# A change to a kernel

A Trainium2 kernel in raw Bass. Each change is traced through the code before it is run; then its result is given, and at the end why.

## The inputs

From the reference program:

~~~python
kernel_name = 'mk_decoder_postln_d1_seqx_r8_ee6d6b'
~~~

The reference program's inputs, by name, type and shape:

~~~text
x: float32 [2, 512, 128]
ctx_1024: float32 [2, 154, 128]
L0_attn_Wq: float32 [128, 128]
L0_attn_Wk: float32 [128, 128]
L0_attn_Wv: float32 [128, 128]
L0_attn_Wf: float32 [128, 16]
L0_attn_Wbet: float32 [128, 16]
L0_attn_Wo: float32 [128, 128]
L0_attn_delta: float32 [16]
L0_attn_lamb_params: float32 [128]
L0_attn_norm_weight: float32 [128]
L0_attn_gate_w1: float32 [128, 8]
L0_attn_gate_w2: float32 [8, 128]
L0_xattn_Wq: float32 [128, 128]
L0_xattn_bq: float32 [128]
L0_xattn_Wk: float32 [128, 128]
L0_xattn_bk: float32 [128]
L0_xattn_Wv: float32 [128, 128]
L0_xattn_bv: float32 [128]
L0_xattn_Wo: float32 [128, 128]
L0_xattn_bo: float32 [128]
L0_ffn_keys: float32 [16, 128]
L0_ffn_w1: float32 [16, 512, 128]
L0_ffn_b1: float32 [16, 512]
L0_ffn_w2: float32 [16, 128, 512]
L0_ffn_b2: float32 [16, 128]
L0_ffn_rw: float32 [16, 128]
L0_ffn_rb: float32 [16]
~~~

## The kernel

This version passes the check below. Parts that the changes do not touch are left out, as marked.

~~~python
from contextlib import ExitStack
import concourse.bass as bass
from concourse import mybir
F32 = mybir.dt.float32
F32R = mybir.dt.float32r
U32 = mybir.dt.uint32
ALU = mybir.AluOpType
ACT = mybir.ActivationFunctionType
AX = mybir.AxisListType
P = 128
B, S, D = 2, 512, 128
H, DH = 16, 8
TB = S // P
# ... lines 14 to 18 left out
CR = C - P
NQ = H // 4
E, F = 16, 512
FC = F // P
TOPK = 4
NB = S * TOPK // P + E - 1
GROUP = 4
# ... lines 26 to 32 stand in the diff
NORM_EPS = 1e-5
SM_SCALE = DH ** -0.5
LNEXP = "natural_log_exp_and_others"
GELU_SET = "gelu_and_others"
# ... lines 37 to 41 left out
def decoder_layer(nc, xTok, xT, ctxT, wqkv, wsmall, gw2, wo, cols, rowsb, xw, keysrw, b2, wT, consts, xg, yt, out):
    ctx = ExitStack()
    with ctx:
        def sb(name, shape, dt=F32):
            return ctx.enter_context(nc.sbuf_tensor(name, shape, dt))
        def sem(name):
            return ctx.enter_context(nc.semaphore(name))
        def f(ap):
            return ap.bitcast(F32)
# ... lines 51 to 57 stand in the diff
        gw2_sb = sb("gw2_sb", [DH, D])
        wo_sb = sb("wo_sb", [P, D])
        cols_sb = sb("cols_sb", [P, 3 + 2 * NQ])
        rows_sb = sb("rows_sb", [P, 3 * D + E])
# ... lines 62 to 64 left out
        const_sb = sb("const_sb", [P, 2 * P + DH * P + NQ * 4 + E + P + TB + NB + TB * TOPK])
# ... lines 66 to 87 left out
        KS = sb("KS", [P, B, NQ, 4, C], F32R)
        Kr = sb("Kr", [P, B, NQ, 4, 32], F32R)
        Vm = sb("Vm", [P, B, H, 32])
        Vr = sb("Vr", [P, B, NQ, 4, 32])
        nmx = sb("nmx", [P, TB, P])
# ... lines 93 to 101 stand in the diff
        Akv = sb("Akv", [P, DH, S])
        M = sb("M", [P, DH, DH + 1, G])
        U = Akk[:].rearrange("p k (j g) -> p k j g", g=G)
        tmp = sb("tmp", [P, 24 * G])
        zeros = tmp[:, 0:512]
        rpiv = sb("rpiv", [P, G])
        xsol = sb("xsol", [P, S])
        og = sb("og", [P, S])
        osq = sb("osq", [P, S])
        orr = sb("orr", [P, S])
        attn = osq
        res = sb("res", [P, TB, D])
        stats = sb("stats", [P, TB, 6])
# ... lines 115 to 117 left out
        x1 = og[:].rearrange("p (t d) -> p t d", t=TB)
        x1T = xsol
        QS = sb("QS", [P, NQ, S], F32R)
        Pt = sb("Pt", [P, 4, S])
        mh = Pt[:, 0, :].bitcast(F32R)
        prob = [Pt[:, r, :] for r in range(4)] + [og[:], osq[:], orr[:], xsol[:]]
        shared = sb("shared", [P, TB * TOPK * XC])
        Osb = shared[:, 0:NQ * S].rearrange("p (q s) -> p q s", q=NQ)
        xrows = shared[:].rearrange("p (r t c) -> p r t c", r=TOPK, t=TB)
# ... lines 127 to 129 left out
        x2 = sb("x2", [P, B, TB, D])
        acc = x2
        x2T = sb("x2T", [P, S])
# ... lines 133 to 136 left out
        idx4 = sb("idx4", [P, TB, TOPK])
        w4s = sb("w4s", [P, B, TB, TOPK])
        wsum = sb("wsum", [P, TB])
        oneh = sb("oneh", [P, TB * TOPK, E])
        gates = sb("gates", [P, B * TB, E])
# ... lines 142 to 144 left out
        blocks = sb("blocks", [P, E])
        blocks_to = sb("blocks_to", [P, E])
        slot_of = sb("slot_of", [P, TB, E])
        slots_f = sb("slots_f", [P, TB * TOPK])
# ... lines 149 to 155 stand in the diff
        hT = flat_hid[:, 0:2 * F].rearrange("p (k c s) -> p k c s", k=2, c=FC)
        ytok = flat_hid[:, 2 * F:2 * F + TB * TOPK * D].rearrange("p (t r d) -> p t r d", t=TB, r=TOPK)
        xgT = flat_hid[:, 2 * F + TB * TOPK * D:2 * F + TB * TOPK * D + 2 * P].rearrange("p (k s) -> p k s", k=2)
        ysb = flat_hid[:, 2 * F + TB * TOPK * D + 2 * P:].rearrange("p (k d) -> p k d", k=YSLOTS)
        fin = x_sb
        scratch = Pt[:].rearrange("p r s -> p (r s)")
        kx = scratch[:, 0:NQ * B * C].rearrange("p (q n) -> p q n", q=NQ)
        vx = scratch[:, NQ * B * C:NQ * B * C + 2 * B * D].rearrange("p (k b n) -> p k b n", k=2, b=B)
        kE = scratch[:, 4 * S - E:]
        scratch = shared[:, 0:NQ * S]
        kxS = scratch[:, 0:NQ * B * C].bitcast(F32R).rearrange("p (q n) -> p q n", q=NQ)
        ctxR = scratch[:, NQ * B * C:NQ * B * C + B * 4 * 32].rearrange("p (b a n) -> p b a n", b=B, a=4)
        softtmp = scratch[:, 4 * S - D:]
# ... lines 169 to 171 left out
        rep_ready rep_used eliminated zeros_ready kk_ready tr_ready m_ready solved qsT_ready okv_ready oT_ready og_ready
        ogsq_ready ogms_ready ogr_ready attn_ready attny_ready stats_ready rstd_ready x1_ready x1T_ready x1T_sb
        xq_ready qh_ready ql_ready ms_ready mx_ready nmx_ready nm_ready mh_ready qm_ready sc_ready p_ready pv_done
        ox_sb xt_ready on_ready onT_ready onT_sb xy_ready x2_ready x2T_ready x2T_sb lg_ready xsq_ready
# ... lines 176 to 186 stand in the diff
                 ("rep", 5), ("rep", 6)]
        FRONT = (FIRST + [("rep", 7), ("tr", 0), ("tr", 1), ("rep", 8), ("tr", 2), ("rep", 9), ("tr", 3), ("rep", 10),
                          ("tr", 4), ("rep", 11), ("rep", 12)],
# ... lines 190 to 199 left out
        def front_bank(b, item):
            return FRONT[b].index(item) % 4
        def front_read(item, b):
            if isinstance(item, tuple):
                kind, n = item
                return ("rep_used", NR * b + n + 1) if kind == "rep" else ("m_ready", state_read(b, n))
# ... lines 206 to 217 stand in the diff
        @block.sync
        def _(sp):
            for n, (dst, src) in enumerate((
                    (wqkv_sb[:], wqkv), (xT_sb[:, 0], xT[:, 0]), (wsmall_sb[:], wsmall), (cols_sb[:], cols),
                    (const_sb[:, 0:2 * P], consts[:, 0:2 * P]), (gw2_sb[:], gw2), (rows_sb[:, 0:D], rowsb[0]),
                    (ctxT_sb[:], ctxT), (xT_sb[:, 1], xT[:, 1]), (const_sb[:, 2 * P:], consts[:, 2 * P:]),
                    (x_sb[:], xTok), (wo_sb[:], wo))):
                sp.dma_start(dst, src).then_inc(s["ld_x" if n < N_X else "ld_first" if n < N_FIRST else "ld_attn"], 16)
            for dst, src in ((rows_sb[:, D:2 * D], rowsb[1]), (rows_sb[:, 2 * D:3 * D], rowsb[2]),
                             (rows_sb[:, 3 * D:], rowsb[3]), (xw_sb, xw), (keysrw_sb, keysrw), (b2_sb, b2)):
                sp.dma_start(dst[:], src).then_inc(s["ld_late"], 16)
            sp.wait_ge(s["fill_ready"], 1)
            for b in range(B):
                sp.dma_start(xg[b].rearrange("(n p) c -> p n c", p=P), bc(fill[:], 1, NB)).then_inc(s["xg_filled"], 16)
            def weights(b, i):
                n = NB * b + i
# ... lines 234 to 240 stand in the diff
                if k >= XSLOTS:
                    last = NB * ((k - XSLOTS) // NG) + min(GROUP * ((k - XSLOTS) % NG + 1), NB) - 1
                    for slot, count in enumerate(y_scatters(last)):
                        if count:
                            sp.wait_ge(y_out[slot], 16 * count)
                n0, n1 = GROUP * g, min(GROUP * (g + 1), NB)
                sp.dma_start(xgs[:, k % XSLOTS, 0:n1 - n0, :],
                             xg[b][n0 * P:n1 * P].rearrange("(n p) c -> p n c", p=P)).then_inc(xg_in[k % XSLOTS], 16)
            def token_rows(b):
                for slot, count in enumerate(y_scatters(NB * (b + 1) - 1)):
# ... lines 251 to 258 stand in the diff
                sp.wait_ge(s["expert_ready"], b + 1)
# ... lines 260 to 272 stand in the diff
                sp.wait_ge(s["fin_ready"], TB * (b + 1))
                sp.dma_start(out[:, b], fin[:, b]).then_inc(s["out_done"], 16)
            sp.wait_ge(s["out_done"], 16 * B)
        @block.tensor
        def _(pe):
            mm = nc.tensor.matmul
            def inc(ins, name):
                ins.then_inc(s[name], 1)
            def keep_warm(bank, n):
                for _ in range(n):
                    mm(PS[:, bank, :], ident, xT_sb[:, 0, :], start=True, stop=True)
            def front(b, item):
                n = FRONT[b].index(item)
# ... lines 286 to 290 left out
                elif b:
                    name, value = front_read(FRONT[b - 1][bank::4][-1], b - 1)
                    pe.wait_ge(s[name], value)
                xt = xT_sb[:, b, :]
                o = PS[:, bank, :]
                if item == "q":
                    for t in range(TB):
                        last = mm(o[:, t * P:(t + 1) * P], xt[:, t * P:(t + 1) * P], wq, start=True, stop=True)
                    inc(last, "q_ready")
                elif item == "k":
                    inc(mm(o, wqkv_sb[:, 1, :], xt, start=True, stop=True), "k_ready")
                elif item == "zb":
                    inc(mm(o, wfb[:, 1, :], xt, start=True, stop=True), "zb_ready")
                elif item == "zf":
                    inc(mm(o, wfb[:, 0, :], xt, start=True, stop=True), "zf_ready")
                elif item == "ksum":
                    pe.wait_ge(s["ksq_ready"], b + 1)
                    inc(mm(o, headones, sq, start=True, stop=True), "ksum_ready")
                elif item == "gh":
                    inc(mm(o[0:DH, :], gw1, xt, start=True, stop=True), "gh_ready")
                elif item == "g2":
                    pe.wait_ge(s["ghc_ready"], b + 1)
                    inc(mm(o, gw2_sb[:], gateh, start=True, stop=True), "g2_ready")
                elif item[0] == "rep":
# ... lines 315 to 317 left out
                    inc(mm(o, wrep[:, 0, n, :] if n < NK else wrep[:, 1, n - NK, :], xt, start=True, stop=True),
# ... lines 319 to 325 left out
            def solutions(b):
# ... lines 327 to 330 left out
            def head_outputs(b, js):
                for j in js:
                    pe.wait_ge(s["okv_ready"], DH * b + j + 1)
                    last = mm(PS[:, 5, :], sel[:, j, :], Akv[:, j, :], start=(j == 0), stop=(j == DH - 1))
# ... lines 335 to 339 left out
            def attn_projection(b):
# ... lines 341 to 345 left out
            def x1_transposes(b):
# ... lines 347 to 350 left out
            def cross_queries(b):
# ... lines 352 to 372 left out
            def scores(b, i):
# ... lines 374 to 399 left out
            def head_rows(b):
# ... lines 401 to 413 left out
            def cross_projection(b):
                pe.wait_ge(s["onT_sb"], b + 1)
                for t in range(TB):
                    last = mm(PS[:, 5, t * P:(t + 1) * P], OnT[:, t * P:(t + 1) * P], xwo, start=True, stop=True)
                inc(last, "xy_ready")
            def x2_transposes(b):
                pe.wait_ge(s["x2_ready"], TB * (b + 1))
                for t in range(TB):
                    last = nc.tensor.transpose(PS[:, 6, t * P:(t + 1) * P], x2[:, b, t, :], ident)
                inc(last, "x2T_ready")
            def logits(b):
                pe.wait_ge(s["rc_ready"], 1)
                pe.wait_ge(s["x2T_sb"], b + 1)
                for t in range(TB):
                    last = mm(PS[:, 7, t * E:(t + 1) * E], x2T[:, t * P:(t + 1) * P], rcomb[:], start=True, stop=True)
                inc(last, "lg_ready")
            def prefixes(b):
# ... lines 431 to 433 left out
                for t in range(TB):
                    mm(counts, onesq[:], mask[:, t, :], start=(t == 0), stop=(t == TB - 1))
                mm(PS[:, 7, 0:TB * E], before_me, chosen, start=True, stop=False)
                for t in range(1, TB):
                    last = mm(PS[:, 7, t * E:TB * E], onesq[:], chosen[:, 0:(TB - t) * E], start=False, stop=(t == TB - 1))
# ... lines 439 to 444 left out
            def bias_rows(b):
                pe.wait_ge(s["gT_sb"], b + 1)
                for t in range(TB):
                    last = mm(PS[:, 5, t * P:(t + 1) * P], gatesT[:, t * P:(t + 1) * P], b2_sb[:], start=True, stop=True)
                inc(last, "acc_in_ready")
            def setup():
# ... lines 451 to 453 left out
                inc(mm(PS[:, 4, 0:E], onesq[:], keysq[:], start=True, stop=True), "key_ready")
                pe.wait_ge(s["ctxR_ready"], 1)
                for b in range(B):
                    mm(PS[:, 5, b * D:(b + 1) * D], ctxT_sb[:, b, 0:P], xwv, start=True, stop=True)
                    last = mm(PS[:, 5, (B + b) * D:(B + b + 1) * D], ctxR[:, b, :, :].rearrange("p a n -> p (a n)"),
                              xwv, start=True, stop=True)
                inc(last, "vx_ready")
                for qd in range(NQ):
                    if qd >= 2:
                        pe.wait_ge(s["kx_sb"], qd - 1)
                    inc(mm(PS[0:96, 6 + qd % 2, 0:B * C], w3[:, 1, qd, :, :].rearrange("p r n -> p (r n)"),
# ... lines 465 to 467 left out
            def transpose_rows(n):
                b, i = divmod(n, NB)
                k = NG * b + i // GROUP
                if i % GROUP == 0:
                    pe.wait_ge(xg_in[k % XSLOTS], 16 * (k // XSLOTS + 1))
                if n:
                    pe.wait_ge(s["xgT_sb"], n)
                inc(nc.tensor.transpose(PS[:, XT_BANK, 0:P], xgs[:, k % XSLOTS, i % GROUP, 0:D], ident), "xgT_ready")
            def up(n):
                pe.wait_ge(s["xgT_sb"], n + 1)
                pe.wait_ge(w_in[n % WSLOTS], 16 * (n // WSLOTS + 1))
# ... lines 479 to 485 stand in the diff
                pe.wait_ge(s["gelu_ready"], n + 1)
# ... lines 487 to 493 stand in the diff
                for i in range(2):
                    transpose_rows(NB * b + i)
                up(NB * b)
# ... lines 497 to 504 left out
            for _ in range(3):
                mm(PS[:, 7, :], zeros[:, 0:P], zeros, start=True, stop=True)
# ... lines 507 to 525 left out
            solutions(0)
# ... lines 527 to 531 left out
            attn_projection(0)
            front(1, ("rep", 6))
            x1_transposes(0)
            cross_queries(0)
# ... lines 536 to 548 left out
            scores(0, 0)
            scores(0, 1)
# ... lines 551 to 570 left out
            parts = {"gates0": lambda b: gate_work(0), "solutions": solutions,
# ... lines 572 to 590 left out
        def _(act):
            A = nc.scalar.activation
            count = {}
            def step(ins, name="act_chain"):
                ins.then_inc(s[name], 1)
                count[name] = count.get(name, 0) + 1
                act.wait_ge(s[name], count[name])
            def copy(dst, src, name):
                step(nc.scalar.copy(dst, src), name)
            def norm_tables(norm):
                nc.scalar.preload_act_table_set(LNEXP)
                norm(1)
# ... lines 603 to 608 left out
            def front(b):
# ... lines 610 to 612 left out
                if b:
                    act.wait_ge(s["kv_ready"], DH * b)
                    nc.scalar.copy(kbeta, bank["k"]).then_inc(s["kcp_ready"], 1)
# ... lines 616 to 619 left out
                if b:
                    nc.scalar.copy(qtok, bank["q"]).then_inc(s["qcp_ready"], 1)
# ... lines 622 to 624 left out
                step(A(fgt[:], bank["zf"], ACT.Sigmoid, bias=delta_col), "f_ready")
                act.wait_ge(s["gh_ready"], b + 1)
                copy(gateh, bank["gh"][0:DH, :], "ghc_ready")
                act.wait_ge(s["g2_ready"], b + 1)
                step(A(gateT[:, b, :], bank["g2"], ACT.Sigmoid), "gate_ready")
                nc.scalar.preload_act_table_set(LNEXP)
            def states(b):
                act.wait_ge(s["m_zero"], 1)
                for m in range(NM):
                    d, entries, i0, i1 = state_copy(m)
                    act.wait_ge(s["tr_ready"], NK * b + d + 1)
                    copy(entries, PS[:, front_bank(b, ("tr", d)), :].rearrange("p (g i) -> p i g", i=DH)[:, i0:i1, :],
# ... lines 637 to 640 left out
            def head_norms(b):
                act.wait_ge(s["ogms_ready"], b + 1)
                rsqrt(orr[:], PS[:, 6, :], "ogr_ready", scale=1.0 / DH, eps=NORM_EPS)
# ... lines 644 to 646 left out
            def x1_columns(b):
                act.wait_ge(s["x1T_ready"], b + 1)
                copy(x1T[:], PS[:, 4, :], "x1T_sb")
            def cross_queries(b):
                for n, qd in enumerate((1, 2, 3, 0)):
                    act.wait_ge(s["xq_ready"], NQ * b + n + 1)
                    step(A(QS[0:96, qd, :], PS[0:96, 4 + qd, :], ACT.Identity, bias=cols_sb[0:96, 3 + qd:4 + qd]),
                         "qh_ready")
            def maxima(b):
                act.wait_ge(s["nm_ready"], b + 1)
                act.wait_ge(s["v_ready"], B)
                copy(mh[96:P, :], PS[96:P, 4, :], "mh_ready")
# ... lines 659 to 663 left out
            def norm_columns(b):
                act.wait_ge(s["onT_ready"], b + 1)
                copy(OnT[:], PS[:, 4, :], "onT_sb")
            def token_squares(b):
                act.wait_ge(s["x2_ready"], TB * (b + 1))
# ... lines 669 to 677 stand in the diff
            def top_weights(b):
                act.wait_ge(s["w4_diff"], b + 1)
                step(A(w4s[:, b], w4s[:, b], ACT.Exp), "w4_ready")
            def gate_columns(b):
                act.wait_ge(s["gT_ready"], b + 1)
                copy(gatesT, PS[0:E, 4, :], "gT_sb")
            def rows_column(n):
                act.wait_ge(s["xgT_ready"], n + 1)
                if n >= 2:
                    act.wait_ge(s["h_ready"], n - 1)
                copy(xgT[:, n % 2, :], PS[:, XT_BANK, 0:P], "xgT_sb")
            def gelus(n):
                act.wait_ge(s["h_ready"], n + 1)
                if n >= 2:
# ... lines 692 to 698 stand in the diff
                if n >= YSLOTS:
                    act.wait_ge(y_out[n % YSLOTS], 16 * (n // YSLOTS))
                copy(ysb[:, n % YSLOTS, :], PS[:, Y_BANK, 0:D], "ysb_ready")
            def begin(b):
                rows_column(NB * b)
                rows_column(NB * b + 1)
                gelus(NB * b)
                rows_column(NB * b + 2)
# ... lines 707 to 713 stand in the diff
            nc.scalar.preload_act_table_set(LNEXP)
            act.wait_ge(s["pool_set"], 1)
            act.wait_ge(s["ld_first"], 16 * (N_FIRST - N_X))
# ... lines 717 to 720 left out
            step(A(softtmp, softtmp, ACT.Ln, bias=1.0), "lamb_ln")
# ... lines 722 to 726 left out
            copy(kE, PS[:, 4, 0:E], "kE_sb")
            act.wait_ge(s["vx_ready"], 1)
            copy(vx.rearrange("p k b n -> p (k b n)"), PS[:, 5, :], "vx_sb")
            for qd in range(NQ):
                act.wait_ge(s["kx_ready"], qd + 1)
                step(A(kx[0:96, qd, :], PS[0:96, 6 + qd % 2, 0:B * C], ACT.Identity,
                       bias=cols_sb[0:96, 3 + NQ + qd:4 + NQ + qd]), "kx_sb")
            front(1)
            act.wait_ge(s["kxS_ready"], 1)
            for b in range(B):
                for qd in range(NQ):
                    for a in range(4):
                        A(KS[:, b, qd, a, :], f(kxS[:, qd, b * C:(b + 1) * C]), ACT.Copy,
                          scale=hmask[:, qd, a:a + 1]).then_inc(s["act_chain"], 1)
                        count["act_chain"] += 1
                act.wait_ge(s["act_chain"], count["act_chain"])
                copy(Kr[:, b, :, :, 0:CR].rearrange("p q a n -> p (q a) n"),
# ... lines 744 to 746 left out
            head_norms(0)
            layer_rstd(1)
            x1_columns(0)
            cross_queries(0)
            states(1)
            maxima(0)
            for i in range(20):
                exps(0, i)
            norm_columns(0)
# ... lines 756 to 774 stand in the diff
                     "x2_transposes": second_columns, "weigh": top_weights, "gates1": gate_columns}
            i = 0
            for stage in SCHEDULE:
                if stage == "begin":
                    begin(0)
                elif stage == "step":
                    ffn_step(0, i)
                    i += 1
                elif stage in parts:
                    parts[stage](1)
# ... lines 785 to 791 stand in the diff
        @block.gpsimd
        def _(pool):
            Gp = nc.gpsimd
            count = {}
            def step(ins, name="pool_chain"):
                ins.then_inc(s[name], 1)
                count[name] = count.get(name, 0) + 1
                pool.wait_ge(s[name], count[name])
            Gp.memset(fill[:, 0:D], 0.0)
            step(Gp.memset(fill[:, D:].bitcast(U32), UNUSED), "fill_ready")
            Gp.memset(epst[:, 0:1], L2_EPS)
            step(Gp.memset(epst[:, 1:2], NORM_EPS), "pool_set")
            pool.wait_ge(s["ld_first"], 16 * (N_FIRST - N_X))
            step(Gp.tensor_copy(wrep[:, 1, :, :].rearrange("p j (h i) -> p j h i", h=H),
                                bc(wqkv_sb[:, 2, :].rearrange("p (h j) -> p j h", h=H), 3, DH)), "wrepv_ready")
            Gp.memset(onesq[:], 1.0)
            Gp.memset(f(Kr[:]), 0.0)
            Gp.memset(Vr[:], 0.0)
            Gp.memset(nmx[:], 0.0)
            Gp.memset(Vm[:], 0.0)
            step(Gp.memset(M[:], 0.0), "m_zero")
            step(Gp.memset(ctxR, 0.0))
            pool.wait_ge(s["ld_attn"], 16 * (N_ATTN - N_FIRST))
            step(Gp.tensor_copy(ctxR[:, :, :, 0:CR], bc(ctxT_sb[:, :, P:C], 2, 4)), "ctxR_ready")
            pool.wait_ge(s["lamb_ln"], 1)
            step(Gp.tensor_scalar(lamb[:], lamb_row, 0.0, LAMBDA_LOWER, ALU.max, ALU.add))
            step(Gp.tensor_tensor(lamb[:], lamb[:], softtmp, ALU.add), "lamb_ready")
            pool.wait_ge(s["ld_late"], 16 * N_LATE)
            for k in range(2):
                last = Gp.tensor_copy(w3[:, k], bc(xw_sb[:, k, :].rearrange("p (q n) -> p q n", q=NQ), 2, 3))
# ... lines 822 to 824 left out
            step(Gp.tensor_scalar(rcomb[:], keysrw_sb[:, 0, :], 2.0, None, ALU.mult))
            step(Gp.tensor_tensor(rcomb[:], rcomb[:], keysrw_sb[:, 1, :], ALU.add), "rc_ready")
            pool.wait_ge(s["kE_sb"], 1)
            step(Gp.tensor_tensor(cE[:], rb_row, kE, ALU.subtract), "cE_ready")
            pool.wait_ge(s["kx_sb"], NQ)
            step(Gp.tensor_copy(kxS[0:96], kx[0:96]))
            step(Gp.memset(f(kxS[96:P]), 1.0))
            step(Gp.tensor_tensor(kxS[32:64], kx[32:64], f(kxS[32:64]), ALU.subtract), "kxS_ready")
            pool.wait_ge(s["vx_sb"], 1)
            for b in range(B):
                step(Gp.tensor_tensor(Vm[:, b, :, 0:DH], vx[:, 0, b, :].rearrange("p (h k) -> p h k", h=H),
                                      bv_row.rearrange("p (h k) -> p h k", h=H), ALU.add))
                step(Gp.memset(Vm[:, b, :, DH:DH + 1], 1.0))
                for a in range(4):
                    rows = slice(32 * a, 32 * a + CR)
                    step(Gp.tensor_tensor(
                        Vr[rows, b, :, a, 0:DH],
                        vx[rows, 1, b, :].rearrange("p (q a k) -> p q a k", q=NQ, a=4)[:, :, a, :],
                        bv_row[rows, :].rearrange("p (q a k) -> p q a k", q=NQ, a=4)[:, :, a, :], ALU.add))
                    last = Gp.memset(Vr[rows, b, :, a, DH:DH + 1], 1.0)
# ... lines 845 to 850 stand in the diff
                    Gp.indirect_dma_start(
                        xg[b], bass.IndirectOffsetOnAxis(slots[:, t * TOPK + r:t * TOPK + r + 1], 0),
                        xrows[:, r, t, :], None, bounds_check=NB * P - 1, oob_is_err=False).then_inc(s["xg_done"], 16)
            def scatter_y(b, i):
                n, k = NB * b + i, NG * b + i // GROUP
                pool.wait_ge(s["ysb_ready"], n + 1)
                Gp.indirect_dma_start(
# ... lines 858 to 874 stand in the diff
                        scatter_rows(1, range(TOPK * q, TOPK * (q + 1)))
                        scatter_y(0, done + q)
                    done += TB
                elif stage == "step" and not routed:
# ... lines 879 to 885 left out
        def _(dve):
            V = nc.vector
            count = {}
            def step(ins, name="dve_chain"):
                ins.then_inc(s[name], 1)
                count[name] = count.get(name, 0) + 1
                dve.wait_ge(s[name], count[name])
            def emit(ins, name="dve_chain"):
                ins.then_inc(s[name], 1)
                count[name] = count.get(name, 0) + 1
            def tt(o, a, c, op, name="dve_chain"):
                step(V.tensor_tensor(o, a, c, op), name)
            def flat(ap):
                return ap.rearrange("p t d -> p (t d)")
# ... lines 900 to 905 stand in the diff
            def normalise(dst, signal, src=res):
                dve.wait_ge(s["rstd_ready"], count["stats_ready"])
                for t in range(TB):
                    (step if t == TB - 1 else emit)(
                        V.tensor_scalar(dst[:, t, :], src[:, t, :], mv[:, t, 0:1], rstd[:, t:t + 1],
                                        ALU.subtract, ALU.mult), signal)
            def key_vectors(b):
                dve.wait_ge(s["qsq_ready"], b + 1)
                step(V.tensor_reduce(qss[:], qsq.rearrange("p (g i) -> p g i", i=DH), AX.X, ALU.add), "qss_ready")
                dve.wait_ge(s["kcp_ready"], b + 1)
                dve.wait_ge(s["kinv_ready"], b + 1)
                tt(kbeta, kbeta, kinv, ALU.mult)
                dve.wait_ge(s["beta_ready"], b + 1)
                tt(kbeta, kbeta, beta, ALU.mult)
                tt(kc[:], kbeta, kinv, ALU.mult, "kvec_ready")
# ... lines 921 to 923 left out
            def product(b, n, dst):
                dve.wait_ge(s["rep_ready"], NR * b + n + 1)
                emit(V.tensor_tensor(dst, (kc if n < NK else kbeta)[:], PS[:, front_bank(b, ("rep", n)), :], ALU.mult),
                     "rep_used")
            def recurrence(b, n, added):
                dve.wait_ge(s["rep_used"], NR * b + n + 1)
                name, _ = scanned(b, n)
                emit(V.tensor_tensor_scan(Akk[:, n, :] if n < NK else Akv[:, n - NK, :], fgt[:], added, 0.0,
                                          ALU.mult, ALU.add), name)
# ... lines 933 to 937 left out
            def scans(b):
                places = (prod, flat(x2[:, 0]), flat(x2[:, 1]))
# ... lines 940 to 951 left out
            def right_sides(b):
                dve.wait_ge(s["qinv_ready"], b + 1)
                dve.wait_ge(s["qcp_ready"], b + 1)
                tt(M[:, :, DH, :].rearrange("p i g -> p g i"), qtok.rearrange("p (g i) -> p g i", i=DH),
                   bc(qinv[:], 2, DH), ALU.mult, "qn_ready")
            def diagonal(b):
# ... lines 958 to 961 left out
                tt(Md, Md, bc(lamb[:].rearrange("p (h i) -> p i h", h=H), 2, TB), ALU.add)
            def eliminate(b, k, parts=range(5)):
                n = DH - 1 - k
                if 0 in parts:
                    step(V.reciprocal(rpiv[:], M[:, k, k, :]), "eliminated" if k == DH - 1 else "dve_chain")
                    tt(U[:, k, k:, :], M[:, k, k + 1:, :], bc(rpiv[:], 1, n + 1), ALU.mult)
                cut = k + 1 + (n // 2 if n >= 4 else n)
                for part, i0, i1 in ((1, k + 1, cut), (3, cut, DH)):
                    ni, nj = i1 - i0, DH + 1 - i0
                    if not ni:
                        continue
                    upd = tmp[:, 0:ni * nj * G].rearrange("p (i j g) -> p i j g", i=ni, j=nj)
                    if part in parts:
                        tt(upd, bc(M[:, k, i0:i1, :], 2, nj), bc(U[:, k, i0 - 1:, :], 1, ni), ALU.mult)
                    if part + 1 in parts:
                        tt(M[:, i0:i1, i0:, :], M[:, i0:i1, i0:, :], upd, ALU.subtract)
            def substitute(b):
# ... lines 979 to 984 left out
            def outputs(b):
# ... lines 986 to 988 left out
            def gated(b):
# ... lines 990 to 1002 left out
            def cross_queries(b):
# ... lines 1004 to 1020 left out
            def maxima(b):
# ... lines 1022 to 1025 left out
            def head_sums(b, qd):
                if b:
                    dve.wait_ge(s["xg_done"], 16 * TB * TOPK * b)
                dve.wait_ge(s["pv_done"], 20 * b + 5 * (qd + 1))
                step(V.tensor_copy(Osb[:, qd, :], PS[:, 4 + qd % 2, :]), "ox_sb")
            def head_rows(b):
# ... lines 1032 to 1034 left out
                tt(On, T[:, :, 0:DH], bc(rden[:], 2, DH), ALU.mult, "on_ready")
            def cross_residual(b):
                dve.wait_ge(s["xy_ready"], b + 1)
                tt(flat(res[:]), flat(x1b), PS[:, 5, :], ALU.add)
                layer_stats()
            def x2_rows(b):
                normalise(x2[:, b], "x2_ready")
            def choose(b):
                w4 = w4s[:, b]
                dve.wait_ge(s["lg_ready"], b + 1)
                dve.wait_ge(s["cE_ready"], 1)
                tt(logit[:], PS[:, 7, 0:TB * E].rearrange("p (t e) -> p t e", t=TB), bc(cE[:], 1, TB), ALU.add)
# ... lines 1047 to 1050 left out
                tt(w4, top8[:, :, 0:TOPK], bc(top8[:, :, 0], 2, TOPK), ALU.subtract, "w4_diff")
                for t in range(TB):
                    step(V.max_index(idx8[:, t, :], top8[:, t, :], logit[:, t, :]))
                step(V.tensor_copy(idx4[:], idx8[:, :, 0:TOPK]))
                tt(oneh[:], bc(iota, 1, TB * TOPK), bc(idx4[:].rearrange("p t r -> p (t r)"), 2, E), ALU.is_equal)
                step(V.tensor_reduce(mask[:], oneh[:].rearrange("p (t r) e -> p t e r", t=TB), AX.X, ALU.add), "mask_ready")
            def route(b):
# ... lines 1058 to 1060 left out
                step(V.tensor_reduce(blocks[:], over, AX.X, ALU.add))
                step(V.tensor_tensor_scan(blocks_to[:], onesq[:, 0:E], blocks[:], 0.0, ALU.mult, ALU.add))
                tt(blocks[:], blocks_to[:], blocks[:], ALU.subtract)
                step(V.scalar_tensor_tensor(slot_of[:], bc(blocks[:], 1, TB), float(P),
                                            PS[:, 7, 0:TB * E].rearrange("p (t e) -> p t e", t=TB), ALU.mult, ALU.add))
                own = tmp[:, 0:TB * TOPK * E].rearrange("p (t r e) -> p t r e", t=TB, r=TOPK)
                tt(own, oneh[:].rearrange("p (t r) e -> p t r e", t=TB), bc(slot_of[:], 2, TOPK), ALU.mult)
                step(V.tensor_reduce(slots_f[:], own.rearrange("p t r e -> p (t r) e"), AX.X, ALU.add))
                if b:
                    dve.wait_ge(s["xg_done"], 16 * TB * TOPK * b)
# ... lines 1071 to 1073 left out
                step(V.tensor_reduce(expert_f[:], after, AX.X, ALU.add))
                step(V.tensor_scalar(expert[0:1, b, :], expert_f[:], float(E - 1), None, ALU.min), "expert_ready")
            def weigh(b):
                w4 = w4s[:, b]
                dve.wait_ge(s["w4_ready"], b + 1)
                step(V.tensor_reduce(wsum[:], w4, AX.X, ALU.add))
                step(V.reciprocal(wsum[:], wsum[:]))
                tt(w4, w4, bc(wsum[:], 2, TOPK), ALU.mult)
                tt(oneh[:], oneh[:], bc(w4.rearrange("p t r -> p (t r)"), 2, E), ALU.mult)
                step(V.tensor_reduce(gates[:, b * TB:(b + 1) * TB, :],
                                     oneh[:].rearrange("p (t r) e -> p t e r", t=TB), AX.X, ALU.add), "g_ready")
            def start_sums(b):
                dve.wait_ge(s["xrows_ready"], TOPK * (b + 1))
                dve.wait_ge(s["acc_in_ready"], b + 1)
                tt(flat(acc[:, b]), flat(x2[:, b]), PS[:, 5, :], ALU.add, "acc_init")
            def y_rows(n):
                dve.wait_ge(s["y_ready"], n + 1)
# ... lines 1091 to 1101 stand in the diff
                 "wrep_ready")
            wk_heads = wqkv_sb[:, 1, :].rearrange("p (h j) -> p h j", h=H)
            for d in range(NK):
                rolled = wrep[:, 0, d, :].rearrange("p (h i) -> p h i", h=H)
                emit(V.tensor_copy(rolled[:, :, 0:DH - d], wk_heads[:, :, d:DH]), "wrep_ready")
                if d:
                    emit(V.tensor_copy(rolled[:, :, DH - d:DH], wk_heads[:, :, 0:d]), "wrep_ready")
# ... lines 1109 to 1115 left out
            for k in range(DH):
                eliminate(0, k)
            substitute(0)
            outputs(0)
            key_vectors(1)
            scan(1, 0)
            gated(0)
# ... lines 1123 to 1130 left out
            cross_queries(0)
            score_maxima(0, range(NQ * TB))
            scan(1, 7)
            maxima(0)
# ... lines 1135 to 1143 left out
            eliminate(1, 0, (0, 1))
            head_sums(0, 2)
            eliminate(1, 0, (2,))
            head_sums(0, 3)
            head_rows(0)
            eliminate(1, 0, (3,))
            cross_residual(0)
# ... lines 1151 to 1156 stand in the diff
                gated(b)
                head_normed(b)
            def values(b):
                for qd in range(NQ):
                    head_sums(b, qd)
            parts = {"gates0": lambda b: start_sums(0), "substitute": substitute, "outputs": outputs, "gated": gated_heads,
# ... lines 1163 to 1183 stand in the diff
    import numpy as np
    import concourse.bacc as bacc
    from concourse.bass_utils import run_bass_kernel_spmd
    a = {k: np.asarray(v) for k, v in inputs.items()}
    def w(name):
        return a["L0_" + name]
    def token_blocks(v):
        return v.reshape(B, TB, P, D).transpose(2, 0, 1, 3)
# ... lines 1192 to 1198 left out
    consts = np.zeros((P, 2 * P + DH * P + NQ * 4 + E + P + TB + NB + TB * TOPK), np.float32)
# ... lines 1200 to 1212 left out
    tables[:, E + P + TB + NB:] = ((np.arange(TB)[None, :, None] * P + r[:, None, None]) * TOPK
                                   + np.arange(TOPK)[None, None, :]).reshape(P, TB * TOPK)
    consts[:, 2 * P + DH * P:2 * P + DH * P + NQ * 4] = hm.reshape(P, NQ * 4)
    arrays = {
# ... lines 1217 to 1228 left out
        "wT": np.concatenate([
# ... lines 1230 to 1237 left out
    out = nc.dram_tensor("out", (B, S, D), F32, kind="ExternalOutput").ap()
    xg = [nc.dram_tensor(f"xg_{b}", (NB * P, XC), F32).ap() for b in range(B)]
    yt = [nc.dram_tensor(f"yt_{b}", (S * TOPK, D), F32).ap() for b in range(B)]
    rows = [t.pop(k).rearrange("(o n) -> o n", o=1).broadcast_to((P, n))
            for k, n in (("lamb", D), ("bv", D), ("bo", D), ("rb", E))]
    decoder_layer(nc, rowsb=rows, xg=xg, yt=yt, out=out.rearrange("b (t p) d -> p b t d", p=P), **t)
    r = run_bass_kernel_spmd(nc, [{f"in_{k}": v for k, v in arrays.items()}], core_ids=[0])
    return r.results[0]["out"]
~~~

## The check

Each version is built for the chip and then run in the instruction-level simulator with its race detector on. The run must end, and the outputs must be finite and agree with the reference within bounds. A version can fail by a data race, a semaphore race, a deadlock, NaN or inf, wrong values, a read of memory that it has not written, or a refusal by the build. The simulator fills memory that was never written with NaN and refuses most reads of bytes that still belong to an earlier tile. The race detector takes semaphore waits and drains, with what follows from them, as order. Queue order serves between TensorE's matmuls and transposes, except in the row-tile case below; on another engine it does not order a compute instruction's write after an earlier compute instruction's read, whatever the distance. It also counts as data races, when nothing orders them, two engines on one PSUM bank and 32-partition quadrant, reads included; two matmuls from different row tiles of one tiling mode into one bank and quadrant; and two Pool instructions in which different Q7 cores both read or both write the same 16 partitions, the cores being counted from each operand's start partition. A wait on an engine's compute instruction covers its earlier compute instructions. Most reads of SBUF or PSUM bytes last written under another tensor's name are refused, padding included.

## Change 1, to the kernel above

~~~diff
--- before.py
+++ after.py
@@ -26,7 +26,7 @@
 NG = -(-NB // GROUP)
 XC = D + 1
 WN = 2 * F + FC
-WSLOTS, XSLOTS, YSLOTS = 3, 3, 6
+WSLOTS, OWN_WSLOTS, XSLOTS, YSLOTS = 5, 3, 3, 6
 UNUSED = S * TOPK
 LAMBDA_LOWER = 0.25
 L2_EPS = 1e-6
@@ -51,7 +51,8 @@
         PS = ctx.enter_context(nc.psum_tensor("PS", [P, 8, 512], F32))
         epst = sb("epst", [P, 2])
         x_sb = sb("x_sb", [P, B, TB, D])
-        xT_sb = sb("xT_sb", [P, B, S])
+        front_x = sb("front_x", [P, WN])
+        xT_sb = front_x[:, 0:B * S].rearrange("p (b s) -> p b s", b=B)
         ctxT_sb = sb("ctxT_sb", [P, B, C])
         wqkv_sb = sb("wqkv_sb", [P, 3, D])
         wsmall_sb = sb("wsmall_sb", [P, 2 * H + DH])
@@ -93,9 +94,9 @@
         hid = sb("hid", [P, 2, FC, S])
         sq, qsq, beta, kinv, qtok, kbeta, prod, gateh = (hid[:, i // FC, i % FC, :] for i in range(2 * FC))
         gateh = gateh[0:DH, :]
-        fgt = sb("fgt", [P, S])
+        front_k = sb("front_k", [P, WN])
+        fgt, kc = front_k[:, 0:S], front_k[:, S:2 * S]
         gateT = sb("gateT", [P, B, S])
-        kc = sb("kc", [P, S])
         qss = sb("qss", [P, G])
         qinv = sb("qinv", [P, G])
         Akk = sb("Akk", [P, DH, S])
@@ -149,7 +150,7 @@
         slots = sb("slots", [P, TB * TOPK], U32)
         expert_f = sb("expert_f", [1, NB])
         expert = sb("expert", [1, B, NB], U32)
-        wt = sb("wt", [P, WSLOTS, WN])
+        wt = sb("wt", [P, OWN_WSLOTS, WN])
         xgs = wrep[:].rearrange("p k j n -> p (k j n)")[:, 0:XSLOTS * GROUP * XC].rearrange(
             "p (k n c) -> p k n c", k=XSLOTS, n=GROUP)
         flat_hid = hid[:].rearrange("p k c s -> p (k c s)")
@@ -176,11 +177,17 @@
         m_zero w4_diff w4_ready g_ready gT_ready gT_sb acc_in_ready acc_init keysq_ready key_ready kE_sb kx_ready kx_sb
         fill_ready xg_filled xrows_ready mask_ready prefix_ready slots_ready expert_ready xg_done
         vx_ready vx_sb rc_ready ks_ready v_ready cE_ready kxS_ready
-        dve_chain act_chain pool_chain xgT_ready xgT_sb h_ready gelu_ready y_ready ysb_ready yt_in out_done fin_ready"""
+        dve_chain act_chain pool_chain xgT_ready xgT_sb h_ready gelu_ready y_ready ysb_ready out_done fin_ready"""
         s = {n: sem(n) for n in names.split()}
         w_in = [sem(f"w_in_{i}") for i in range(WSLOTS)]
         xg_in = [sem(f"xg_in_{i}") for i in range(XSLOTS)]
+        yt_in = [sem(f"yt_in_{i}") for i in range(TB)]
         y_out = [sem(f"y_out_{i}") for i in range(YSLOTS)]
+        def weight_slot(n):
+            k = n % WSLOTS
+            if k < OWN_WSLOTS:
+                return wt[:, k, :]
+            return (front_x, front_k)[k - OWN_WSLOTS][:]
         block = ctx.enter_context(nc.Block())
         N_X, N_FIRST, N_ATTN, N_LATE = 2, 5, 12, 6
         FIRST = ["k", "q", "ksum", "zb", "zf", ("rep", 0), ("rep", 1), "gh", ("rep", 2), ("rep", 3), ("rep", 4), "g2",
@@ -206,12 +213,13 @@
             return {"q": "qcp_ready", "k": "kcp_ready", "zb": "beta_ready", "zf": "f_ready", "ksum": "kinv_ready",
                     "gh": "ghc_ready", "g2": "gate_ready"}[item], b + 1
         XT_BANK, Y_BANK = 2, 3
-        SCHEDULE = (["gates0"] + [f"eliminate{k}" for k in range(1, DH)] + ["begin"] + ["step"] * 3 + ["substitute"]
-                    + ["step"] * 5 + ["solutions", "outputs", "step", "gated", "step", "attn_projection", "step",
-                                      "x1", "x1_transposes", "step", "cross_queries"]
-                    + ["maxima0", "maxima1", "maxima2", "step", "maxima3", "maxima4", "maxima5", "step", "maxima6",
-                       "maxima7", "maxima", "scores", "head_rows", "norms", "x2", "step", "x2_transposes", "step",
-                       "logits", "step", "step", "route", "step", "weigh", "step", "gates1"])
+        SCHEDULE = (["eliminate1b", "eliminate2", "gates0"] + [f"eliminate{k}" for k in range(3, DH)]
+                    + ["substitute", "solutions", "outputs", "begin", "step", "gated", "step", "step", "attn_projection",
+                       "step", "step", "x1", "x1_transposes", "step", "cross_queries"]
+                    + ["maxima0", "maxima1", "step", "maxima2", "maxima3", "step", "maxima4", "maxima5", "step", "maxima6",
+                       "maxima7", "maxima", "step", "scores", "head_rows", "step", "norms", "step", "x2", "x2_transposes",
+                       "step", "logits", "step", "step", "route", "step", "weigh", "step", "gates1"])
+        DVE_ROWS = SCHEDULE[:SCHEDULE.index("x2")].count("step")
         SCHEDULE += ["step"] * (NB - SCHEDULE.count("step"))
         def y_scatters(n):
             return [(n - k) // YSLOTS + 1 for k in range(YSLOTS)]
@@ -234,7 +242,7 @@
                 if n >= WSLOTS:
                     sp.wait_ge(s["y_ready"], n - WSLOTS + 1)
                 e = sp.value_load(expert[0:1, b, i:i + 1], min_val=0, max_val=E - 1)
-                sp.dma_start(wt[:, n % WSLOTS, :], wT[bass.ds(e, 1)].rearrange("o p n -> (o p) n")).then_inc(
+                sp.dma_start(weight_slot(n), wT[bass.ds(e, 1)].rearrange("o p n -> (o p) n")).then_inc(
                     w_in[n % WSLOTS], 16)
             def rows_in(b, g):
                 k = NG * b + g
@@ -251,8 +259,9 @@
                     sp.wait_ge(y_out[slot], 16 * count)
                 if b:
                     sp.wait_ge(s["fin_ready"], TB)
-                sp.dma_start(ytok.rearrange("p t r d -> p t (r d)"),
-                             yt[b].rearrange("(t p r) d -> p t (r d)", p=P, r=TOPK)).then_inc(s["yt_in"], 16)
+                rows = yt[b].rearrange("(t p r) d -> p t (r d)", p=P, r=TOPK)
+                for t in range(TB):
+                    sp.dma_start(ytok[:, t].rearrange("p r d -> p (r d)"), rows[:, t]).then_inc(yt_in[t], 16)
             sp.wait_ge(s["rep_used"], 2 * NR)
             sp.wait_ge(s["kv_ready"], 2 * DH)
             for b in range(B):
@@ -260,13 +269,13 @@
                 for i in range(WSLOTS):
                     weights(b, i)
                 sp.wait_ge(s["xg_done"], 16 * TB * TOPK * (b + 1))
-                rows_in(b, 0)
-                rows_in(b, 1)
+                for g in range(XSLOTS):
+                    rows_in(b, g)
                 if b:
                     token_rows(0)
                 for i in range(WSLOTS, NB):
                     weights(b, i)
-                    if i % GROUP == 0 and i // GROUP + 1 < NG:
+                    if i % GROUP == 0 and XSLOTS <= i // GROUP + 1 < NG:
                         rows_in(b, i // GROUP + 1)
             token_rows(1)
             for b in range(B):
@@ -479,7 +488,7 @@
                 if n >= 2:
                     pe.wait_ge(s["gelu_ready"], n - 1)
                 for c in range(FC):
-                    last = mm(PS[:, n % 2, c * P:(c + 1) * P], wt[:, n % WSLOTS, c * P:(c + 1) * P], xgT[:, n % 2, :],
+                    last = mm(PS[:, n % 2, c * P:(c + 1) * P], weight_slot(n)[:, c * P:(c + 1) * P], xgT[:, n % 2, :],
                               start=True, stop=True)
                 inc(last, "h_ready")
             def down(n):
@@ -487,7 +496,7 @@
                 if n:
                     pe.wait_ge(s["ysb_ready"], n)
                 for c in range(FC):
-                    last = mm(PS[:, Y_BANK, 0:D], hT[:, n % 2, c, :], wt[:, n % WSLOTS, F + c * D:F + (c + 1) * D],
+                    last = mm(PS[:, Y_BANK, 0:D], hT[:, n % 2, c, :], weight_slot(n)[:, F + c * D:F + (c + 1) * D],
                               start=(c == 0), stop=(c == FC - 1))
                 inc(last, "y_ready")
             def begin(b):
@@ -669,9 +678,6 @@
                 for t in range(TB):
                     step(A(osq[:, t * P:(t + 1) * P], x2[:, b, t, :], ACT.Square, accum_out=xsq[:, t:t + 1]),
                          "xsq_ready")
-            def pair_rows(b):
-                for r in range(TOPK):
-                    copy(xrows[:, r, :, 0:D], x2[:, b], "xrows_ready")
             def x2_columns(b):
                 act.wait_ge(s["x2T_ready"], b + 1)
                 copy(x2T[:], PS[:, 6, :], "x2T_sb")
@@ -692,7 +698,7 @@
                     act.wait_ge(s["y_ready"], n - 1)
                 for c in range(FC):
                     last = A(hT[:, n % 2, c, :], PS[:, n % 2, c * P:(c + 1) * P], ACT.Gelu,
-                             bias=wt[:, n % WSLOTS, 2 * F + c:2 * F + c + 1])
+                             bias=weight_slot(n)[:, 2 * F + c:2 * F + c + 1])
                 step(last, "gelu_ready")
             def y_rows(n):
                 act.wait_ge(s["y_ready"], n + 1)
@@ -707,7 +713,7 @@
             def ffn_step(b, i):
                 if i + 1 < NB:
                     gelus(NB * b + i + 1)
-                if b == 0:
+                if b == 0 and i < DVE_ROWS:
                     y_rows(i)
                 if i + 3 < NB:
                     rows_column(NB * b + i + 3)
@@ -756,19 +762,18 @@
             layer_rstd(2)
             x2_columns(0)
             token_squares(0)
-            pair_rows(0)
             top_weights(0)
             act.wait_ge(s["kv_ready"], 2 * DH)
             def gated(b):
+                nc.scalar.preload_act_table_set(LNEXP)
                 head_squares(b)
-                norm_tables(lambda _: head_norms(b))
+                head_norms(b)
             def cross(b):
                 for i in range(20):
                     exps(b, i)
             def second_columns(b):
                 x2_columns(b)
                 token_squares(b)
-                pair_rows(b)
             parts = {"gates0": lambda b: gate_columns(0), "gated": gated, "x1": lambda b: norm_tables(lambda _: layer_rstd(3)),
                      "x1_transposes": x1_columns, "cross_queries": cross_queries, "maxima": maxima, "scores": cross,
                      "norms": norm_columns, "x2": lambda b: norm_tables(lambda _: layer_rstd(4)),
@@ -785,7 +790,7 @@
             begin(1)
             for i in range(NB):
                 ffn_step(1, i)
-                if i == 3 + TOPK:
+                if i == 3 + TB:
                     norm_tables(lambda _: layer_rstd(5))
                     nc.scalar.preload_act_table_set(GELU_SET)
             norm_tables(lambda _: layer_rstd(6))
@@ -845,6 +850,10 @@
                     if a < 3:
                         step(last)
                 step(last, "v_ready")
+            def pair_rows(b):
+                pool.wait_ge(s["x2_ready"], TB * (b + 1))
+                for r in range(TOPK):
+                    step(Gp.tensor_copy(xrows[:, r, :, 0:D], x2[:, b]), "xrows_ready")
             def scatter_rows(b, pairs):
                 for n in pairs:
                     r, t = divmod(n, TB)
@@ -858,17 +867,19 @@
                     yt[b], bass.IndirectOffsetOnAxis(xgs[:, k % XSLOTS, i % GROUP, D:D + 1].bitcast(U32), 0),
                     ysb[:, n % YSLOTS, :], None, bounds_check=UNUSED - 1, oob_is_err=False).then_inc(y_out[n % YSLOTS], 16)
             def route(b):
-                pool.wait_ge(s["xrows_ready"], TOPK * (b + 1))
                 step(Gp.tensor_copy(xrows[:, :, :, D:D + 1].bitcast(U32).rearrange("p r t o -> p t (r o)"),
                                     pair_ids.rearrange("p (t r) -> p t r", t=TB)))
                 pool.wait_ge(s["xg_filled"], 16 * B)
                 pool.wait_ge(s["slots_ready"], b + 1)
+            pair_rows(0)
             route(0)
             scatter_rows(0, range(TB * TOPK))
             done = 0
             routed = False
             for stage in SCHEDULE:
-                if stage == "route":
+                if stage == "x2":
+                    pair_rows(1)
+                elif stage == "route":
                     routed = True
                     route(1)
                     for q in range(TB):
@@ -900,6 +911,8 @@
             def layer_stats(src=res):
                 for t in range(TB):
                     (step if t == TB - 1 else emit)(V.bn_stats(stats[:, t, :], src[:, t, :]))
+                aggregate()
+            def aggregate():
                 for t in range(TB):
                     last = V.bn_aggr(mv[:, t, :], stats[:, t, :])
                 step(last, "stats_ready")
@@ -1091,11 +1104,12 @@
                 if n >= YSLOTS:
                     dve.wait_ge(y_out[n % YSLOTS], 16 * (n // YSLOTS))
                 step(V.tensor_copy(ysb[:, n % YSLOTS, :], PS[:, Y_BANK, 0:D]), "ysb_ready")
-            def combine(b, r):
-                dve.wait_ge(s["yt_in"], 16 * (b + 1))
-                for t in range(TB):
-                    (step if t == TB - 1 else emit)(V.scalar_tensor_tensor(
-                        acc[:, b, t, :], ytok[:, t, r, :], w4s[:, b, t, r:r + 1], acc[:, b, t, :], ALU.mult, ALU.add))
+            def combine(b, t):
+                dve.wait_ge(yt_in[t], 16 * (b + 1))
+                for r in range(TOPK):
+                    step(V.scalar_tensor_tensor(acc[:, b, t, :], ytok[:, t, r, :], w4s[:, b, t, r:r + 1], acc[:, b, t, :],
+                                                ALU.mult, ALU.add))
+                step(V.bn_stats(stats[:, t, :], acc[:, b, t, :]))
             step(V.memset(zeros, 0.0), "zeros_ready")
             dve.wait_ge(s["ld_first"], 16 * (N_FIRST - N_X))
             step(V.tensor_copy(wfb[:].rearrange("p k (h i) -> p (k h) i", h=H), bc(wsmall_sb[:, 0:2 * H], 2, DH)),
@@ -1151,6 +1165,7 @@
             x2_rows(0)
             eliminate(1, 0, (4,))
             choose(0)
+            eliminate(1, 1, (0, 1, 2))
             route(0)
             weigh(0)
             def gated_heads(b):
@@ -1163,21 +1178,27 @@
                      "attn_projection": attn_residual, "x1": x1_rows, "cross_queries": cross_queries, "maxima": maxima,
                      "scores": values, "head_rows": head_rows, "norms": cross_residual, "x2": x2_rows, "logits": choose,
                      "route": route, "weigh": weigh, "gates1": start_sums}
-            parts |= {f"eliminate{k}": lambda b, k=k: eliminate(b, k) for k in range(1, DH)}
+            parts |= {f"eliminate{k}": lambda b, k=k: eliminate(b, k) for k in range(2, DH)}
+            parts["eliminate1b"] = lambda b: eliminate(b, 1, (3, 4))
             parts |= {f"maxima{n}": lambda b, n=n: score_maxima(b, (2 * n, 2 * n + 1)) for n in range(8)}
+            i = 0
             for stage in SCHEDULE:
-                if stage in parts:
+                if stage == "step":
+                    if i >= DVE_ROWS:
+                        y_rows(i)
+                    i += 1
+                elif stage in parts:
                     parts[stage](1)
-            between = {3 + r: lambda r=r: combine(0, r) for r in range(TOPK)}
-            between |= {3 + TOPK: lambda: layer_stats(acc[:, 0]),
-                        5 + TOPK: lambda: normalise(fin[:, 0], "fin_ready", acc[:, 0])}
+            between = {3 + t: lambda t=t: combine(0, t) for t in range(TB)}
+            between |= {3 + TB: lambda: aggregate(),
+                        5 + TB: lambda: normalise(fin[:, 0], "fin_ready", acc[:, 0])}
             for i in range(NB):
                 y_rows(NB + i)
                 if i in between:
                     between[i]()
-            for r in range(TOPK):
-                combine(1, r)
-            layer_stats(acc[:, 1])
+            for t in range(TB):
+                combine(1, t)
+            aggregate()
             normalise(fin[:, 1], "fin_ready", acc[:, 1])
 _OUTS = [((B, S, D), "float32")]
 def kernel(**inputs):
~~~

### Trace

1. The hunks in order.
 - Constants: `WSLOTS` goes from 3 to 5, with `OWN_WSLOTS` 3.
 - `front_x` now holds `xT_sb`, and `front_k` holds `fgt` and `kc`. Both are [P, WN]. `wt` keeps 3 slots.
 - Semaphores: `yt_in` becomes one per t, `w_in` becomes five, and `weight_slot` is added.
 - `SCHEDULE` is reordered and `DVE_ROWS` is added.
 - SP: weight destinations, `token_rows` split in four, and three row groups loaded up front.
 - PE and ACT: operands come from `weight_slot`. ACT loses `pair_rows`, `gated` changes its table loads, and `y_rows` runs on ACT only below `DVE_ROWS`.
 - Pool gains `pair_rows`.
 - DVE: `aggregate` is split off, `combine` goes by t, elimination 1 is split, and `y_rows` runs in the schedule.

2. Sizes. F=512 and FC=4, so WN=1028. `xT_sb` takes 1024 of these columns, and `fgt` with `kc` takes 1024. Growth is 4 floats in each of two tensors, 32 bytes per partition, and `wt` does not grow. Weights and front data share the names `front_x` and `front_k`. The weight DMA writes all 1028 columns before `up` reads them.

3. Can weights 3 and 4 land on live front data? SP first runs `sp.wait_ge(s["rep_used"], 2 * NR)`, `kv_ready` 2*DH and `expert_ready` 1. The last replicated product implies that PE's `("rep", 12)` matmul and the front matmuls before it are done. `kv_ready` covers the DVE scans that read `fgt`, and `product` is the printed reader of `kc`. `expert_ready` also comes after all of DVE's batch 1 preparation, because `eliminate(1, 1, (0, 1, 2))` precedes `route(0)`. These accesses are closed.

4. One more reader of `xT_sb` is `keep_warm`: `mm(PS[:, bank, :], ident, xT_sb[:, 0, :], ...)`. Would a call after `prefixes(0)` race with weight 3 into `front_x`? Nothing would order such a call before the DMA. The calls fall in left-out PE lines, so this cannot be settled. No printed line makes a late call.

5. Weight ring. Here n=0..4 take slots 0..4. n=5 waits `y_ready` 1, so down(0) is done. n=35 waits `y_ready` 31, which is down(30). down(n) waits `gelu_ready` n+1, so ACT's bias read is covered too. `up(35)` uses slot 0 and waits 16*8, and loads 0,5,...,35 are eight. Each next increment on a slot's semaphore follows the wait on the previous one through `y_ready`. This ring holds.

6. Row groups. NB=31 and NG=8. g=0,1,2 go first. The loop then gives i=8→3, 12→4, 16→5, 20→6, 24→7, so every group is loaded once. k=3 waits scatters 0..3, k=6 waits 0..15, and k=10 waits 0..30. k=6 blocks SP before weight 21. Scatter 15 is issued inside Pool's `route`, at 15 steps, well before step 20 needs weight 21. In batch 1, k=8 waits scatters through 23, and k=10 needs the last scatter of batch 0, as `token_rows(0)` does anyway. No cycle forms here.

7. Schedule counts. Steps before `x2` are 1+2+2+1+1+1+1+1+1+1=12, so `DVE_ROWS`=12. Before `route` there are 15. ACT fills `ysb` for 0..11 and DVE fills 12..30. DVE's first copy waits `y_ready` 13, and down(12) waited `ysb_ready` 12, so all ACT increments precede DVE's. DVE's own `step` then waits for `ysb_ready` 1 with the value already at 12 or more. Does that empty wait expose something? No later DVE instruction reads `ysb`. Pool waits n+1, PE waits n, and reuse waits `y_out`. The split therefore leaves no ambiguous wait.

8. Deadlock around Pool. At `x2` Pool has scattered 0..11 and waits `x2_ready` 8. DVE reaches x2 through ACT's rstd, and ACT's last `y_rows(11)` needs only scatter 5. DVE's `y_rows(12)` needs scatter 6. In `route`, Pool interleaves scatters 15..18. `y_rows(18)` needs scatter 12 and `y_rows(21)` needs 15. The latter follows `slots_ready` 2, which DVE gave earlier. Each of these waits for a scatter points to an earlier stage.

9. `pair_rows` on Pool. Operands are SBUF only and start at partition 0, so each core keeps its own partitions. `x2` is waited for by `x2_ready`. `xrows` overlaps `Osb`. PE's reads of `Osb` lead to the residual and then to x2. DVE's batch 1 `head_sums` waits for `xg_done` before overwriting `shared`. The ID column is written by `route` on Pool, with a `step` before the DMA. `start_sums` still waits `xrows_ready`, now from Pool.

10. ACT's `pair_rows` used to cover ACT's `token_squares` read of x2 before `start_sums` overwrites it. Is that read now loose? `weigh(b)` waits `w4_ready` b+1, incremented by an ACT instruction after `token_squares(b)`, and `weigh` precedes `start_sums(b)` in both batches. PE's x2 transposes are ordered through `lg_ready` in `choose`. Both reads stay ordered.

11. Elimination 1. n=6 and cut=5. Parts 1 and 2 finish rows 2..4 in `tmp`, `route(0)` reuses `tmp` for `own`, and part 3 rewrites `tmp` before part 4 reads it. `U[:, 1]` and M's row 1 stay intact. eliminate(1, 0) finished with part 4 before this. `gates0` after eliminate2 still precedes `outputs`, which releases PE's bank 5 writes. The mathematics is unchanged.

12. `combine(b, t)`: each t has its own `yt_in[t]` reaching 16*(b+1). The second load waits `fin_ready` 4. All four products per t are stepped, and so is bn_stats, so `aggregate` reads settled `stats`. ACT's `i == 3 + TB` is 7, as before. `rows[:, t]` and `ytok[:, t]` both have 512 elements per partition.

13. `gated` loads LNEXP for squares and norms. The later Gelu needs its own set, and the Trainium skill (ScalarE: Activation LUTs) says a compiler pass puts a load before each activation that needs one. Nothing wrong follows.

14. Weighing. No printed line yields a fault. The riskiest new access is the weight DMA into `front_x`. `sp.wait_ge(s["rep_used"], 2 * NR)` closes it for the front matmuls, and only unseen `keep_warm` calls could reopen it as a data race. The forecast is a pass.

Verdict before the run: it passes the check (chance of passing: 73 in 100).

### Result

The version passed the check. It also gave the right result on a Trainium2 chip.

## Why change 1 passed

A near version deadlocked:

~~~text
DeadlockException: Deadlock detected!
simulate(): machine quiescent with 6 timeline(s) still parked — deadlock:
  Core 0: PE waits for SP, SP waits for PE.
  Core 0: PE is stuck at I-1650 (EventSemaphore, just before kernel.py:484): xg_in_2 (Sem223) is 0 and must be >= 16. SP I-347 (DMACopy, kernel.py:255) would add 16, but comes 37 instructions after I-246, where SP is stuck; 3 more instructions would add to it.
  Core 0: SP is stuck at I-246 (TensorLoad, kernel.py:244): y_ready (Sem212) is 6 and must be >= 7. PE I-1681 (Matmult, kernel.py:499) would add 1, but comes 23 instructions after I-1650, where PE is stuck; 55 more instructions would add to it.
[cut]
~~~

From that version to this one:

~~~diff
--- before.py
+++ after.py
@@ -270,11 +270,11 @@
                     weights(b, i)
                 sp.wait_ge(s["xg_done"], 16 * TB * TOPK * (b + 1))
-                rows_in(b, 0)
-                rows_in(b, 1)
+                for g in range(XSLOTS):
+                    rows_in(b, g)
                 if b:
                     token_rows(0)
                 for i in range(WSLOTS, NB):
                     weights(b, i)
-                    if i % GROUP == 0 and i // GROUP + 1 < NG:
+                    if i % GROUP == 0 and XSLOTS <= i // GROUP + 1 < NG:
                         rows_in(b, i // GROUP + 1)
             token_rows(1)
~~~

The likeliest place to break was the row-group supply once `WSLOTS` became 5. In the kernel before the change, SP's loop began at i=3, so i=4 issued group 4//4+1=2. Now weights 0..4 are preloaded and the loop starts at 5. Its first multiple of `GROUP` is 8, which issues group 3.

`for g in range(XSLOTS)` therefore supplies groups 0, 1 and 2, and `XSLOTS <= i // GROUP + 1 < NG` leaves 3..7 to i=8, 12, 16, 20, 24. Each group is loaded once, in order.

The near version kept only `rows_in(b, 0)` and `rows_in(b, 1)`, so group 2 was never issued. Its message shows PE waiting for `xg_in_2` to reach 16 while it is 0; by the code this is the transpose of row 8, k=2. SP waits for `y_ready` 7, which is weight 11 (11-5+1), with six down products done. The SP copy named as the next adder is likely group 5 at i=16, since 5 % 3 = 2, and it comes after the weight wait.

The deciding rule comes from the code: each k that PE waits for must be issued by SP before a wait that depends on PE passing it. The message confirms the cycle.

The trace in hindsight. The forecast was right. Step 6 decided it: its groups 0..2, then 8→3 through 24→7, recount correctly, as do its scatter limits 3, 15, 23 and 30.

Step 3 has one false phrase: "all of DVE's batch 1 preparation". After `route(0)`, batch 1 still has `eliminate1b` and `eliminate2` to `eliminate7` to run; its closure stands on the `rep_used` and `kv_ready` waits.

Step 4's doubt about `keep_warm` rested on left-out calls; the simulator pass settles it for the race detector only. Step 8's scatter count and step 11's ordering through `outputs` also lean partly on left-out lines. The counts 12 and 15 in step 7 are right.

To carry over. When a prefetch depth changes in a loop that also issues another stream by index, list every group issued by the preload and by the loop's new first index, and check that none is skipped before its consumer waits.
